# A change to a kernel

A Trainium2 kernel in raw Bass. Each change is traced through the code before it is run; then its result is given, and at the end why.

## The inputs

The reference program's inputs, by name, type and shape:

~~~text
x: float32 [16, 64, 128, 128]
L0_conv_w1: float32 [64, 64, 20, 20]
L1_conv_w_in: float32 [256, 64, 1, 1]
L1_conv_b_in: float32 [256]
L1_conv_fft_filter: float32 [256, 1, 1, 8, 5]
L1_conv_w_dw: float32 [256, 1, 7, 7]
L1_conv_b_dw: float32 [256]
L1_conv_w_out: float32 [64, 256, 1, 1]
L1_conv_b_out: float32 [64]
~~~

## The kernel

This version passes the check below. Parts that the changes do not touch are left out, as marked.

~~~python
from contextlib import ExitStack
import concourse.bass as bass
from concourse import mybir
F32 = mybir.dt.float32
ACT = mybir.ActivationFunctionType
ALU = mybir.AluOpType
B, CI, H, W = 16, 64, 128, 128
C = 256
CH = C // 128
MODES = 20
NM = MODES * MODES
KC, KP = 4, NM // 4
P = 8
PF = P * P
NJ = H // (2 * P)
R = 4
TAPS = 7
LIVE = [0, 1, 2, 3, 4, 12, 13, 14, 15]
SLOT = [0, 1, 2, 3, 4, 6, 7, 8, 9]
CONST = 5
NS = len(LIVE) + 1
NT = NS + 1
NX = NS * NJ
NZ = NT * NJ
CB = 4
BI = 8
NFAST = 96
MID0, MID1 = 44, 92
def constants():
    import numpy as np
    th = 2 * np.pi / W
    t = np.arange(-R, R + 1, dtype=np.float32)
    g = np.exp(-0.5 * t ** 2)
    g = (g / g.sum()).astype(np.float64)
    def smooth(n):
        m = np.zeros((n, n))
        for i in range(n):
            for k in range(2 * R + 1):
                m[i, min(max(i + k - R, 0), n - 1)] += g[k]
        return m
    u = np.arange(MODES)
    p = np.arange(H)
    c0, s0 = np.cos(th * np.outer(p, u)), np.sin(th * np.outer(p, u))
    c1, s1 = np.cos(th * np.outer(p + 1, u)), np.sin(th * np.outer(p + 1, u))
    basis_h = np.concatenate([c0, s0, c1, s1, np.zeros((H, NFAST - 4 * MODES))], 1)
    basis_w = np.stack([c0, -s0, -s1, -c1], 1)
    ident = np.eye(128)
    sm_c = np.concatenate([smooth(CI).T, np.zeros((CI, NFAST - CI))], 1)
    sh = smooth(H)
    mask = (np.abs(np.fft.fftfreq(W)) <= 0.25).astype(np.float64)
    sw = mask[:, None] * smooth(W)
    cu, su = np.cos(th * np.outer(p, u + 1)), np.sin(th * np.outer(p, u + 1))
    rows = [sh @ c0, -(sh @ s0), -(sh @ su), -(sh @ cu)]
    cols = [sw @ c0, sw @ s0, sw @ cu, sw @ su]
    funcs, lam = [], []
    yy, xx = np.meshgrid(np.arange(P), np.arange(P), indexing="ij")
    nk = P // 2 + 1
    for kx in range(nk):
        edge = kx in (0, P // 2)
        for ky in range(P):
            if edge and ky > P // 2:
                continue
            a = 2 * np.pi * (ky * yy + kx * xx) / P
            w = np.zeros((P, nk))
            if edge:
                w[ky, kx] += 0.5
                w[(-ky) % P, kx] += 0.5
            else:
                w[ky, kx] = 1.0
            own = edge and ky in (0, P // 2)
            n = (1.0 if own else np.sqrt(2.0)) / P
            funcs.append(np.cos(a).ravel() * n)
            lam.append(w.ravel())
            if not own:
                funcs.append(np.sin(a).ravel() * n)
                lam.append(w.ravel())
    v = np.array(funcs)
    assert v.shape == (PF, PF) and np.allclose(v @ v.T, np.eye(PF))
    lam = np.array(lam).T
    v3 = v.reshape(PF, P, P)
    rr = np.stack(rows).reshape(4, H // P, P, MODES)
    cc = np.stack(cols).reshape(4, W // P, P, MODES)[:, LIVE]
    a1 = np.einsum("fyx,ksxv->ksfyv", v3, cc)
    tab = np.zeros((len(LIVE), MODES, MODES, H // P, PF))
    for k in range(4):
        for r in range(H // P):
            tab[:, :, :, r, :] += np.einsum("yu,sfyv->suvf", rr[k, r], a1[k], optimize=True)
    tab *= 0.5 / (H * W)
    tab = tab.reshape(len(LIVE), KC, KP, 2, 4 * 2 * PF).transpose(0, 3, 2, 1, 4)
    synth = tab.reshape(len(LIVE) * 2, KP, KC * 4 * 2 * PF)
    taps = np.zeros((TAPS, TAPS, 2, P, P, 2, PF))
    for dy in range(TAPS):
        for dx in range(TAPS):
            for y in range(P):
                my = y - P // 2 + dy - TAPS // 2
                role, ry = (1, my) if my >= 0 else (0, my + P)
                for x in range(P):
                    mx = x - P // 2 + dx - TAPS // 2
                    side, rx = (1, mx) if mx >= 0 else (0, mx + P)
                    taps[dy, dx, side, y, x, role] = v3[:, ry, rx]
    taps = taps.reshape(TAPS * TAPS, 2 * PF * 2 * PF)
    eight = np.zeros((1, 128))
    eight[0, 0] = eight[0, PF] = float(P)
    out = dict(basis_h=basis_h, basis_w=basis_w.reshape(W, 4 * MODES), ident=ident,
               sm_c=sm_c, lam=np.concatenate([lam, lam], 1), synth=synth, taps=taps, eight=eight)
    return {k: np.ascontiguousarray(a, dtype=np.float32) for k, a in out.items()}, [float(a) for a in g]
def build(nc, a, gauss, out, debug=False):
    kind = "ExternalOutput" if debug else "Internal"
    op_d = nc.dram_tensor("op_scratch", (128, 2, C, PF), F32, kind=kind).ap()
    coef_d = nc.dram_tensor("coef_scratch", (B, CH, 128, 128 * NX), F32, kind=kind).ap()
    z_d = nc.dram_tensor("z_scratch", (C, 128, B, NZ), F32, kind=kind).ap()
    with ExitStack() as keep:
        def sb(name, shape):
            return keep.enter_context(nc.sbuf_tensor(name, shape, F32))
        win_t = sb("win_t", [128, 2, C])
        wout_t = sb("wout_t", [128, CH, CI])
        bias_f = sb("bias_f", [128, CH, 4, 128])
        bdw = sb("bdw", [128, CH])
        bout = sb("bout", [128, 1])
        operators(nc, a, op_d, win_t, wout_t, bias_f, bdw, bout)
        with nc.sbuf_tensor("padded", [128, KC, (B + 2 * R) * CI], F32) as whole:
            padded = whole[0:KP]
            with nc.sbuf_tensor("pair", [128, MODES, MODES, 2, B], F32) as pair:
                with nc.sbuf_tensor("w1", [CI, CI, NM], F32) as w1:
                    analyse(nc, a, pair, w1, whole)
                    mix(nc, pair[0:CI], w1)
                smooth(nc, a, pair, padded)
            coefs(nc, a, gauss, padded, win_t, bias_f, coef_d)
        mid = sb("mid", [128, CH, 2 * P, NJ])
        mid_out = sb("mid_out", [128, 2 * P, NJ])
        conv(nc, a, op_d, coef_d, z_d, mid, mid_out, wout_t, bdw, bout, out)
        project(nc, z_d, mid_out, wout_t, bdw, bout, out)
def operators(nc, a, op_d, win_t, wout_t, bias_f, bdw, bout):
    with ExitStack() as ctx:
        def sb(name, shape):
            return ctx.enter_context(nc.sbuf_tensor(name, shape, F32))
        def sem(name):
            return ctx.enter_context(nc.semaphore(name))
        ident = sb("ident", [128, 128])
        win = sb("win", [128, CH, CI])
        wout = sb("wout", [CI, C])
        wdw = sb("wdw", [128, CH, TAPS * TAPS])
        filt = sb("filt", [128, CH, P * (P // 2 + 1)])
        lam_m = sb("lam_m", [P * (P // 2 + 1), 128])
        eight = sb("eight_sb", [1, 128])
        bin_row = sb("bin_row", [1, C])
        wdw_t = sb("wdw_t", [128, C])
        filt_t = sb("filt_t", [P * (P // 2 + 1), C])
        lam = sb("lam_sb", [128, 2, C])
        taps = sb("taps_sb", [128, 2, PF // 2, 128])
        ops = [sb(f"ops{side}", [128, C, PF]) for side in range(2)]
        ps = [ctx.enter_context(nc.psum_tensor(f"op_ps{i}", [128, 2, C], F32)) for i in range(8)]
        weights_in, taps_in0, trans_done, trans_kept, lam_done, lam_kept = map(
            sem, ("weights_in", "taps_in0", "trans_done", "trans_kept", "lam_done", "lam_kept"))
        op_done, op_kept, op_stored = map(sem, ("op_done", "op_kept", "op_stored"))
        taps_v = a["taps"].rearrange("t (q o s) -> q t o s", q=4, s=128)
        zeroed = sem("zeroed")
        NSMALL = 11
        taps_in = (taps_in0, sem("taps_in1"))
        block = ctx.enter_context(nc.Block())
        @block.sync
        def _(sp):
            for dst, src in (
                (ident[:], a["ident"]),
                (win[:], a["w_in"].rearrange("(h c) i -> c h i", h=CH)),
                (wout[:], a["w_out"]),
                (wdw[:], a["w_dw"].rearrange("(h c) t -> c h t", h=CH)),
                (filt[:], a["fft_filter"].rearrange("(h c) k -> c h k", h=CH)),
                (lam_m[:], a["lam"]),
                (eight[:], a["eight"]),
                (bin_row[:], a["b_in"].rearrange("(a c) -> a c", a=1)),
                (bdw[:], a["b_dw"].rearrange("(h c) -> c h", h=CH)),
                (bout[0:CI, :], a["b_out"].rearrange("(o a) -> o a", a=1)),
                (bout[CI:128, :], a["b_out"].rearrange("(o a) -> o a", a=1)),
            ):
                with nc.allow_non_contiguous_dma(reason="a few hundred words, once"):
                    sp.dma_start(dst, src).then_inc(weights_in, 16)
            for side in range(2):
                sp.wait_ge(op_kept, 32 * (side + 1))
                sp.dma_start(op_d[:, side].rearrange("p c o -> p (c o)"), ops[side][:].rearrange("p c o -> p (c o)")).then_inc(op_stored, 16)
            sp.wait_ge(op_stored, 32)
        @block.gpsimd
        def _(pool):
            pool.wait_ge(zeroed, 3)
            for q in range(4):
                if q >= 2:
                    pool.wait_ge(op_done, 16 * (q - 1))
                pool.dma_start(taps[0:TAPS * TAPS, q % 2], taps_v[q]).then_inc(taps_in[q % 2], 16)
        @block.tensor
        def _(pe):
            pe.wait_ge(weights_in, 16 * NSMALL)
            for h in range(CH):
                cs = slice(128 * h, 128 * (h + 1))
                for e in range(2):
                    nc.tensor.matmul(ps[0][e * CI:(e + 1) * CI, 0, cs], win[:, h, :], ident[:], start=True, stop=True)
                nc.tensor.matmul(ps[1][:, 0, h * CI:(h + 1) * CI], wout[:, cs], ident[0:CI, 0:CI], start=True, stop=True)
                nc.tensor.matmul(ps[2][0:TAPS * TAPS, 0, cs], wdw[:, h, :], ident[:], start=True, stop=True)
                nc.tensor.matmul(ps[3][0:P * (P // 2 + 1), 0, cs], filt[:, h, :], ident[:], start=True, stop=True)
            nc.tensor.matmul(ps[4][:, 0, :], eight[:], bin_row[:], start=True, stop=True).then_inc(trans_done, 1)
            pe.wait_ge(trans_kept, 7)
            for k in range(2):
                nc.tensor.matmul(ps[5][:, k, :], lam_m[:], filt_t[:], start=True, stop=True).then_inc(lam_done, 1)
            for half in range(2):
                for q in range(32):
                    n = 32 * half + q
                    if n % 16 == 0:
                        pe.wait_ge(taps_in[n // 16 % 2], 16 * (n // 32 + 1))
                    if n >= 8:
                        pe.wait_ge(op_kept, n - 7)
                    elif n == 5:
                        pe.wait_ge(lam_kept, 1)
                    for k in range(2):
                        mm = nc.tensor.matmul(ps[n % 8][:, k, :], taps[:, n // 16 % 2, 2 * (n % 16) + k, :], wdw_t[:], start=True, stop=True)
                    mm.then_inc(op_done, 1)
        @block.vector
        def _(dve):
            for q in range(2):
                nc.vector.memset(taps[:, q], 0.0).then_inc(zeroed, 1)
            nc.vector.memset(wdw_t[:], 0.0).then_inc(zeroed, 1)
            dve.wait_ge(zeroed, 3)
            dve.wait_ge(trans_done, 1)
            nc.vector.memset(win_t[:], 0.0).then_inc(trans_kept, 1)
            dve.wait_ge(trans_kept, 1)
            for dst, src in ((win_t[0:CI, 0, :], ps[0][0:CI, 0, :]),
                             (win_t[CI:128, 1, :], ps[0][CI:128, 0, :]),
                             (wout_t[:], ps[1][:, 0, 0:CH * CI].rearrange("c (h o) -> c h o", h=CH)),
                             (wdw_t[0:TAPS * TAPS, :], ps[2][0:TAPS * TAPS, 0, :]),
                             (filt_t[:], ps[3][0:P * (P // 2 + 1), 0, :])):
                nc.vector.tensor_copy(dst, src).then_inc(trans_kept, 1)
            for j in range(4):
                last = nc.vector.tensor_copy(bias_f[:, :, j, :], ps[4][:, 0, :].rearrange("p (h c) -> p h c", h=CH))
            last.then_inc(trans_kept, 1)
            dve.wait_ge(lam_done, 2)
            nc.vector.tensor_copy(lam[:], ps[5][:]).then_inc(lam_kept, 1)
            dve.wait_ge(lam_kept, 1)
            for n in range(64):
                dve.wait_ge(op_done, n + 1)
                q = n % 32
                nc.vector.tensor_tensor(ops[n // 32][:, :, 2 * q:2 * q + 2].rearrange("p c k -> p k c"), ps[n % 8][:],
                                        lam[:], ALU.mult).then_inc(op_kept, 1)
def analyse(nc, a, pair, w1, space):
    IT = 8
    NL = CI // IT
    NX_IN = 4
    F4 = 4 * MODES
    Q = 32
    with ExitStack() as ctx:
        def sb(name, shape):
            return ctx.enter_context(nc.sbuf_tensor(name, shape, F32))
        def sem(name):
            return ctx.enter_context(nc.semaphore(name))
        xin = space[:].rearrange("p k n -> p (k n)")[:, 0:NX_IN * IT * W].rearrange("p (l i w) -> p l i w", l=NX_IN, i=IT)
        basis_h = sb("basis_h_sb", [H, NFAST])
        basis_w = sb("basis_w_sb", [W, 4, MODES])
        ident = sb("ident_m", [MODES, MODES])
        cols = sb("cols", [W, 4, IT, 4, MODES])
        xh = sb("xh", [MODES, NL, IT, MODES])
        col_ps = [ctx.enter_context(nc.psum_tensor(f"col_ps{i}", [W, 4, NFAST], F32)) for i in range(4)]
        xh_ps = [ctx.enter_context(nc.psum_tensor(f"xh_ps{i}", [128, IT, MODES], F32)) for i in range(2)]
        raw_ps = [ctx.enter_context(nc.psum_tensor(f"raw_ps{i}", [CI, MODES // 2, MODES], F32)) for i in range(2)]
        full, pair = pair, pair[0:CI]
        zeros_set = sem("zeros_set")
        raw = pair[:, :, :, 1, :]
        raw_v = raw.rearrange("i (h u) v b -> i h u v b", h=2)
        combined, turned = sem("combined"), sem("turned")
        basis_in, w1_in = sem("basis_in"), sem("w1_in")
        x_in = [sem(f"x_in{t}") for t in range(NX_IN)]
        rows_summed = sem("rows_summed")
        cols_act, cols_dve = sem("cols_act"), sem("cols_dve")
        modes_done = sem("modes_done")
        xh_kept = sem("xh_kept")
        raw_done = sem("raw_done")
        raw_kept = sem("raw_kept")
        block = ctx.enter_context(nc.Block())
        @block.sync
        def _(sp):
            sp.dma_start(basis_h[:], a["basis_h"]).then_inc(basis_in, 16)
            sp.dma_start(basis_w[:], a["basis_w"].rearrange("w (k v) -> w k v", k=4)).then_inc(basis_in, 16)
            sp.dma_start(ident[:], a["ident"][0:MODES, 0:MODES]).then_inc(basis_in, 16)
            for b in range(B):
                for t in range(NL):
                    n = b * NL + t
                    sp.wait_ge(rows_summed, 2 * n + 2)
                    sp.dma_start(xin[:, n % NX_IN], a["x"][b, t * IT:(t + 1) * IT].rearrange("i h w -> h i w"))\
                      .then_inc(x_in[n % NX_IN], 16)
                if b == 1:
                    sp.dma_start(w1[:], a["w1"].rearrange("i o u v -> i o (u v)")).then_inc(w1_in, 16)
            sp.wait_ge(w1_in, 16)
        @block.gpsimd
        def _(pool):
            nc.gpsimd.memset(full[CI:128, :, :, 0, :], 0.0).then_inc(zeros_set, 1)
            pool.wait_ge(zeros_set, 1)
        @block.tensor
        def _(pe):
            pe.sem_inc(rows_summed, 2 * NX_IN)
            pe.sem_inc(modes_done, 2)
            pe.sem_inc(raw_done, 2)
            pe.wait_ge(basis_in, 48)
            with pe.Fori(0, B) as b:
                for half in range(2):
                    for t in range(4 * half, 4 * half + 4):
                        pe.wait_ge(x_in[t % NX_IN], b * (NL // NX_IN * 16) + (t // NX_IN + 1) * 16)
                        for g in range(2):
                            pe.wait_ge((cols_act, cols_dve)[g], b * NL + t + 1)
                            for k in range(4):
                                mm = nc.tensor.matmul(col_ps[2 * (t % 2) + g][:, k, :], xin[:, t % NX_IN, 4 * g + k, :], basis_h[:],
                                                      start=True, stop=True)
                            mm.then_inc(rows_summed, 1)
                    for s in (cols_act, cols_dve):
                        pe.wait_ge(s, b * NL + 4 * half + 6)
                    pe.wait_ge(xh_kept, b * 2 + half + 1)
                    for k in range(4):
                        for t in range(4):
                            mm = nc.tensor.matmul(xh_ps[half][Q * t:Q * t + MODES], basis_w[:, k, :], cols[:, t, :, k, :],
                                                  start=k == 0, stop=k == 3, skip_group_check=True)
                    mm.then_inc(modes_done, 1)
                pe.wait_ge(xh_kept, b * 2 + 4)
                for h in range(2):
                    pe.wait_ge(raw_kept, b * 2 + h + 1)
                    pe.sem_inc(turned, 1)
                    for ul in range(MODES // 2):
                        u = h * (MODES // 2) + ul
                        mm = nc.tensor.transpose(raw_ps[h][:, ul], xh[:, :, :, u].rearrange("v t i -> v (t i)"), ident[:])
                    mm.then_inc(raw_done, 1)
        def copy_cols(copy, eng, b, half, g, kept):
            eng.wait_ge(modes_done, b * 2 + half + 1)
            for t in range(4 * half, 4 * half + 4):
                eng.wait_ge(rows_summed, b * (2 * NL) + 2 * t + g + 1 + 2 * NX_IN)
                copy(cols[:, t % 4, 4 * g:4 * g + 4].rearrange("w i k u -> w i (k u)"),
                     col_ps[2 * (t % 2) + g][:, :, 0:F4]).then_inc(kept, 1)
        @block.scalar
        def _(act):
            act.sem_inc(cols_act, 2)
            act.sem_inc(raw_kept, 2)
            with act.Fori(0, B) as b:
                for half in range(2):
                    copy_cols(nc.scalar.copy, act, b, half, 0, cols_act)
                for h in range(2):
                    act.wait_ge(raw_done, b * 2 + h + 3)
                    dst = raw_v[:, h, :, :, bass.ds(b, 1)].rearrange("i u v b -> i u (v b)")
                    nc.scalar.copy(dst, raw_ps[h][:]).then_inc(raw_kept, 1)
        @block.vector
        def _(dve):
            dve.sem_inc(cols_dve, 2)
            dve.sem_inc(xh_kept, 2)
            with dve.Fori(0, B) as b:
                for half in range(2):
                    copy_cols(nc.vector.tensor_copy, dve, b, half, 1, cols_dve)
                    dve.wait_ge(modes_done, b * 2 + half + 3)
                    if half == 0:
                        dve.wait_ge(raw_done, b * 2 + 2)
                    for t in range(4):
                        last = nc.vector.tensor_copy(xh[:, 4 * half + t], xh_ps[half][Q * t:Q * t + MODES])
                    last.then_inc(xh_kept, 1)
            dve.wait_ge(raw_kept, 2 * B + 2)
            zero, rest, back = slice(0, 1), slice(1, MODES), slice(MODES - 1, 0, -1)
            for u, nu in ((zero, zero), (rest, back)):
                for v, nv in ((zero, zero), (rest, back)):
                    last = nc.vector.tensor_tensor(pair[:, u, v, 0, :], raw[:, nu, nv, :], raw[:, u, v, :], ALU.add)
            last.then_inc(combined, 1)
            dve.wait_ge(combined, 1)
            nc.vector.scalar_tensor_tensor(raw.rearrange("i u v b -> i (u v) b"), raw.rearrange("i u v b -> i (u v) b"), -2.0,
                                           pair[:, :, :, 0, :].rearrange("i u v b -> i (u v) b"), ALU.mult, ALU.add)
def mix(nc, pair, w1):
    with ExitStack() as ctx:
        def sb(name, shape):
            return ctx.enter_context(nc.sbuf_tensor(name, shape, F32))
        def sem(name):
            return ctx.enter_context(nc.semaphore(name))
        w_at = sb("w_at", [CI, 2, MODES, CI])
        sums = sb("sums", [CI, 2, MODES, 2, B])
        mix_ps = [ctx.enter_context(nc.psum_tensor(f"mix_ps{i}", [128, MODES // 2, 2, B], F32)) for i in range(2)]
        at_act, at_dve, sums_ready, mix_begun = map(sem, ("at_act", "at_dve", "sums_ready", "mix_begun"))
        mix_done = sem("mix_done")
        mix_kept = sem("mix_kept")
        block = ctx.enter_context(nc.Block())
        HO = CI // 2
        @block.gpsimd
        def _(pool):
            with pool.Fori(0, MODES // 2) as h:
                for k in range(2):
                    pool.wait_ge(mix_done, 2 * h + k + 1)
                    nc.gpsimd.tensor_copy(sums[:, k].rearrange("i v k b -> i v (k b)"),
                                          pair[:, bass.ds(2 * h + k, 1)].rearrange("i a v k b -> i (a v) (k b)"))\
                      .then_inc(sums_ready, 1)
        @block.scalar
        def _(act):
            with act.Fori(0, MODES // 2) as h:
                for k in range(2):
                    act.wait_ge(mix_done, 2 * h + k + 1)
                    nc.scalar.copy(w_at[:, k, :, 0:HO].rearrange("i v o -> i o v"),
                                   w1[:, 0:HO, bass.ds((2 * h + k) * MODES, MODES)]).then_inc(at_act, 1)
        @block.tensor
        def _(pe):
            pe.sem_inc(mix_done, 2)
            with pe.Fori(0, MODES // 2) as h:
                for k in range(2):
                    pe.wait_ge(at_act, 2 * h + k + 1)
                    pe.wait_ge(at_dve, 2 * h + k + 1)
                    pe.wait_ge(sums_ready, 2 * h + k + 1)
                    pe.wait_ge(mix_kept, 2 * h + k + 1)
                    pe.sem_inc(mix_begun, 1)
                    for v in range(MODES):
                        mm = nc.tensor.matmul(mix_ps[k][(v % 2) * CI:(v % 2 + 1) * CI, v // 2].rearrange("o k b -> o (k b)"),
                                              w_at[:, k, v, :], sums[:, k, v].rearrange("i k b -> i (k b)"),
                                              start=True, stop=True)
                    mm.then_inc(mix_done, 1)
        @block.vector
        def _(dve):
            dve.sem_inc(mix_kept, 2)
            def copy_w(h, k):
                dve.wait_ge(mix_done, 2 * h + k + 1)
                nc.vector.tensor_copy(w_at[:, k, :, HO:CI].rearrange("i v o -> i o v"),
                                      w1[:, HO:CI, bass.ds((2 * h + k) * MODES, MODES)]).then_inc(at_dve, 1)
            def keep(h, k):
                dve.wait_ge(mix_done, 2 * h + k + 3)
                for odd in range(2):
                    last = nc.vector.tensor_copy(
                        pair[:, bass.ds(2 * h + k, 1), odd::2, :, :].rearrange("o a v k b -> o (a v) (k b)"),
                        mix_ps[k][odd * CI:(odd + 1) * CI].rearrange("o v k b -> o v (k b)"))
                last.then_inc(mix_kept, 1)
            copy_w(0, 0)
            copy_w(0, 1)
            with dve.Fori(0, MODES // 2 - 1) as h:
                for k in range(2):
                    keep(h, k)
                    copy_w(h + 1, k)
            keep(MODES // 2 - 1, 0)
            keep(MODES // 2 - 1, 1)
            dve.wait_ge(mix_kept, MODES + 2)
            zero, rest, back = slice(0, 1), slice(1, MODES), slice(MODES - 1, 0, -1)
            for u, nu in ((zero, zero), (rest, back)):
                for v, nv in ((zero, zero), (rest, back)):
                    nc.vector.tensor_tensor(pair[:, u, v, 0, :], pair[:, u, v, 0, :], pair[:, nu, nv, 1, :], ALU.add)
def smooth(nc, a, pair, padded):
    with ExitStack() as ctx:
        def sb(name, shape):
            return ctx.enter_context(nc.sbuf_tensor(name, shape, F32))
        def sem(name):
            return ctx.enter_context(nc.semaphore(name))
        sm_c = sb("sm_c_sb", [128, NFAST])
        ps = [ctx.enter_context(nc.psum_tensor(f"chan_ps{i}", [128, 4, 128], F32)) for i in range(8)]
        smc_in, smc_zero, chan_done, kept_act, kept_dve, padding = map(
            sem, ("smc_in", "smc_zero", "chan_done", "kept_act", "kept_dve", "padding"))
        images = padded.rearrange("m k (b o) -> m k b o", o=CI)
        mixed = pair[:].rearrange("o u v k b -> o (u v) k b")
        block = ctx.enter_context(nc.Block())
        @block.sync
        def _(sp):
            sp.dma_start(sm_c[0:CI, :], a["sm_c"]).then_inc(smc_in, 16)
        @block.gpsimd
        def _(pool):
            nc.gpsimd.memset(sm_c[CI:128, :], 0.0).then_inc(smc_zero, 1)
        @block.tensor
        def _(pe):
            pe.wait_ge(smc_in, 16)
            pe.wait_ge(smc_zero, 1)
            for n in range(4 * KC):
                if n >= 8:
                    pe.wait_ge((kept_act, kept_dve)[n % 2], (n - 8) // 2 + 1)
                for b in range(4):
                    mm = nc.tensor.matmul(ps[n % 8][0:KP, b, 0:NFAST],
                                          mixed[:, (n // 4) * KP:(n // 4 + 1) * KP, 0, 4 * (n % 4) + b],
                                          sm_c[:], start=True, stop=True)
                mm.then_inc(chan_done, 1)
        def keep(copy, eng, kept, n):
            eng.wait_ge(chan_done, n + 1)
            b0 = R + 4 * (n % 4)
            copy(images[:, n // 4, b0:b0 + 4, :], ps[n % 8][0:KP, :, 0:CI]).then_inc(kept, 1)
        @block.scalar
        def _(act):
            for n in range(0, 4 * KC, 2):
                keep(nc.scalar.copy, act, kept_act, n)
        @block.vector
        def _(dve):
            for n in range(1, 4 * KC, 2):
                keep(nc.vector.tensor_copy, dve, kept_dve, n)
            dve.wait_ge(kept_act, 2 * KC)
            dve.wait_ge(kept_dve, 2 * KC)
            for edge, own in ((slice(0, R), R), (slice(B + R, B + 2 * R), B + R - 1)):
                nc.vector.tensor_copy(images[:, :, edge, :],
                                      images[:, :, own, :].unsqueeze(2).broadcast_to([KP, KC, R, CI])).then_inc(padding, 1)
            dve.wait_ge(padding, 2)
def coefs(nc, a, gauss, padded, win_t, bias_f, coef_d):
    NCH = 2 * len(LIVE)
    PIECE = 4 * 2 * PF
    QN = 2
    NY, NC = QN * NCH, 4 * QN * NCH
    STEPS = B // (2 * QN)
    with ExitStack() as ctx:
        def sb(name, shape):
            return ctx.enter_context(nc.sbuf_tensor(name, shape, F32))
        def sem(name):
            return ctx.enter_context(nc.semaphore(name))
# ... lines 495 to 499 left out
        y_ps = [ctx.enter_context(nc.psum_tensor(f"y_ps{i}", [128, PIECE], F32)) for i in range(4)]
        c_ps = [ctx.enter_context(nc.psum_tensor(f"c_ps{i}", [128, 4, 128], F32)) for i in range(4)]
# ... lines 502 to 511 left out
        block = ctx.enter_context(nc.Block())
        @block.sync
        def _(sp):
            with sp.Fori(0, STEPS) as i:
                for n in range(NCH):
                    sp.wait_ge(y_done, i * NY + QN * (n - 1) + NY)
                    sp.dma_start(synth[:, n % 2], a["synth"][n].rearrange("m (k p) -> m k p", k=KC)).then_inc(synth_in[n % 2], 16)
        @block.gpsimd
        def _(pool):
            with pool.Fori(0, STEPS) as i:
                for e in range(2 * QN):
                    for h in range(CH):
                        pool.wait_ge(c_kept, i * NC + (2 * e + h + 1) * NCH + 4)
                        pool.dma_start(coef_d[bass.ds(2 * QN * i + e, 1), h].rearrange("b p n -> p (b n)"),
                                       st[h][:].rearrange("p c s j -> p (c s j)")).then_inc(stored[h], 16)
                        if (e, h) != (0, 0):
                            pool.wait_ge(stored[1 - h], i * (2 * QN * 16) + (e + h) * 16)
                            pool.sem_inc(st_free[1 - h], 1)
                pool.wait_ge(stored[CH - 1], (i + 1) * (2 * QN * 16))
                pool.sem_inc(st_free[CH - 1], 1)
        @block.tensor
        def _(pe):
            pe.sem_inc(y_done, NY)
            pe.sem_inc(c_done, NC)
            with pe.Fori(0, STEPS) as i:
                pe.wait_ge(now_ready, i + 1)
                for n in range(NCH):
                    pe.wait_ge(synth_in[n % 2], i * 16 * (NCH // 2) + 16 * (n // 2) + 16)
                    for q in range(QN):
                        m = QN * n + q
                        pe.wait_ge(y_kept, i * NY + m + 1)
                        for k in range(KC):
                            mm = nc.tensor.matmul(y_ps[m % 4][:], now[:, k, q * 128:(q + 1) * 128], synth[:, n % 2, k, :],
                                                  start=k == 0, stop=k == KC - 1)
                        mm.then_inc(y_done, 1)
                pe.wait_ge(y_kept, (i + 1) * NY + 4)
                for e in range(2 * QN):
                    for h in range(CH):
                        for n in range(NCH):
                            m = (2 * e + h) * NCH + n
                            pe.wait_ge(c_kept, i * NC + m + 1)
                            for j in range(4):
                                mm = nc.tensor.matmul(c_ps[m % 4][:, j, :], y[:, e // 2, n, j * 128:(j + 1) * 128],
                                                      win_t[:, e % 2, h * 128:(h + 1) * 128], start=True, stop=True)
                            mm.then_inc(c_done, 1)
        @block.scalar
        def _(act):
            act.sem_inc(y_kept, 4)
            with act.Fori(0, STEPS) as i:
                act.wait_ge(y_done, i * NY + NY)
                act.wait_ge(smoothed, (i + 1) * (2 * R + 1))
                nc.scalar.copy(now[:], coming[:]).then_inc(now_ready, 1)
                act.wait_ge(c_done, (i + 1) * NC)
                for m in range(NY):
                    act.wait_ge(y_done, i * NY + m + 1 + NY)
                    nc.scalar.copy(y[:, m % QN, m // QN, :], y_ps[m % 4][:]).then_inc(y_kept, 1)
        @block.vector
        def _(dve):
            def smooth_batch(i, addr):
                for t in range(2 * R + 1):
                    src = padded[:, :, addr(t * CI)]
                    if t == 0:
                        step = nc.vector.tensor_scalar(coming[:], src, gauss[0], None, ALU.mult)
                    else:
                        dve.wait_ge(smoothed, i * (2 * R + 1) + t)
                        step = nc.vector.scalar_tensor_tensor(coming[:], src, gauss[t], coming[:], ALU.mult, ALU.add)
                    step.then_inc(smoothed, 1)
            def keep_coefs(i):
                for e in range(2 * QN):
                    for h in range(CH):
                        dve.wait_ge(st_free[h], 2 * QN * i + e + 1)
                        for n in range(NCH):
                            m = (2 * e + h) * NCH + n
                            dve.wait_ge(c_done, i * NC + m + 1 + NC)
                            j = 4 * (n % 2)
                            nc.vector.tensor_tensor(st[h][:, :, SLOT[n // 2], j:j + 4].rearrange("p c j -> p j c"),
                                                    c_ps[m % 4][:], bias_f[:, h], ALU.add).then_inc(c_kept, 1)
            smooth_batch(0, lambda off: slice(off, off + QN * 128))
            dve.sem_inc(c_kept, 4)
            for h in range(CH):
                dve.sem_inc(st_free[h], 1)
            for h in range(CH):
                for j in range(0, NJ, 4):
                    nc.vector.tensor_copy(st[h][:, :, CONST, j:j + 4].rearrange("p c j -> p j c"), bias_f[:, h])\
                      .then_inc(const_set, 1)
            with dve.Fori(0, STEPS - 1) as i:
                dve.wait_ge(now_ready, i + 1)
                smooth_batch(i + 1, lambda off: bass.ds((i + 1) * (QN * 128) + off, QN * 128))
                keep_coefs(i)
            keep_coefs(STEPS - 1)
def first_row(n):
    return n - P // 2 if n >= P // 2 else n - P // 2 + 2 * P
def product_out(nc, ps, zt, n, q, wout_t):
    for h in range(CH):
        for e in range(2):
            mm = nc.tensor.matmul(ps[e * CI:(e + 1) * CI, 0:4 * NZ].rearrange("o (x n) -> o x n", x=4),
                                  wout_t[:, h, :], zt[:, h, 4 * q:4 * q + 4, e, :], start=h == 0, stop=h == CH - 1)
    return mm
def place(nc, img, ps, n, q, bout):
    groups = img[:, first_row(n)::2 * P, :].rearrange("p j (g x) -> p x g j", x=4)
    src = ps[:, 0:4 * NZ].rearrange("p (x t j) -> p x t j", x=4, t=NT)
# ... lines 613 to 616 left out
    for ts, dst in pieces:
        last = nc.vector.tensor_scalar(dst, src[:, :, ts, :], bout[:, 0:1], None, ALU.add)
    return last
def spread_mid(nc, pool, img, mid_out, mid_set):
    for n in range(2 * P):
        nc.gpsimd.tensor_copy(img[:, first_row(n)::2 * P, MID0:MID1],
                              mid_out[:, n].unsqueeze(2).broadcast_to([128, NJ, MID1 - MID0])).then_inc(mid_set, 1)
def conv(nc, a, op_d, coef_d, z_d, mid, mid_out, wout_t, bdw, bout, out):
    NCB = C // CB
    BG = 4
    NG = BI // BG
    PER = CB * NG
    SLOTS = 2 * P
    RUNS = NCB // SLOTS
    HALF = SLOTS // 2 * CB
    NB = 4
    ZB = 4
# ... lines 634 to 636 left out
    with ExitStack() as ctx:
        def sb(name, shape):
            return ctx.enter_context(nc.sbuf_tensor(name, shape, F32))
        def sem(name):
            return ctx.enter_context(nc.semaphore(name))
        def bank(name):
            return ctx.enter_context(nc.psum_tensor(name, [128, 512], F32))
        xs = [sb(f"xs{i}", [128, BI, CB, NX]) for i in range(2)]
        xsh = [sb(f"xsh{i}", [128, BI, CB, NS, NJ + 1]) for i in range(2)]
        op = [sb(f"op{i}", [128, 2, CB, PF]) for i in range(2)]
        z = sb("z_st", [128, 2, CB, BI, NT, NJ])
        z_top = sb("z_top", [32, 2, CB, BI, NT, NJ])
# ... lines 649 to 663 left out
        img_free = sem("first_free")
        flat_in, mid_step, mid_act, mid_done, mid_kept, mid_set = map(
            sem, ("flat_in", "mid_step", "mid_gelu", "mid_done", "mid_kept", "mid_spread"))
        z_v = z_d.rearrange("(h c) x b n -> c h x b n", h=CH)
        flat = zt[0][:, 0].rearrange("c x b n -> c (x b n)")[:, 0:CH * 4 * PF]\
            .rearrange("c (h r s x) -> c h r s x", h=CH, r=2, s=2)
        by_role = sb("by_role", [128, CH, 2, P])
        bin_col = sb("bin_col", [128, CH])
        block = ctx.enter_context(nc.Block())
        def channel(i, s, group):
            return (i - group * RUNS) * HALF + s // 2 * CB + s % 2 * 128
        def load_row(eng, i, n):
            eng.wait_ge(o_done, i * (4 * P) + 2 * n + 2)
            for h in range(CH):
                src = z_v[:, h, n % (2 * P) * P:(n % (2 * P) + 1) * P, bass.ds(2 * i + n // (2 * P) * 2, 2)]
                eng.dma_start(zt[n % ZB][:, h], src).then_inc(z_in[n % ZB], 16)
        @block.sync
        def _(sp):
            for r in range(4):
                sp.sem_inc(stored[r], 32)
            def load(i, s, c, group):
# ... lines 685 to 691 left out
                sp.dma_start(op[k][:, :, c:c + 2].rearrange("p s c o -> p s (c o)"),
                             op_d[:, :, bass.ds(first, 2)].rearrange("p s c o -> p s (c o)"))\
                  .then_inc(xs_in[2 * k + c // 2], 16)
            def store(i, s, c, group):
                for kept in (z_act, z_dve):
                    sp.wait_ge(kept, i * (SLOTS * CB * 2) + 2 * (s * CB + c + 1) + 2 + NB)
                dst = z_d[bass.ds(channel(i, s, group) + c, 2), :, group * BI:(group + 1) * BI].rearrange("c p b n -> p c (b n)")
                for part, src in ((slice(0, 32), z_top), (slice(32, 128), z)):
                    sp.dma_start(dst[part], src[part, s % 2, c:c + 2].rearrange("p c b t j -> p c (b t j)"))\
                      .then_inc(stored[s % 2 * 2 + c // 2], 16)
# ... lines 702 to 726 left out
        def _(pe):
            pe.sem_inc(z_done, 2 * PER)
            def run(i, group):
                for s in range(SLOTS):
                    k = s % 2
                    for c in range(CB):
                        if c % 2 == 0:
                            pe.wait_ge(xs_in[2 * k + c // 2], i * (SLOTS // 2 * 32) + s // 2 * 32 + 32)
                        pe.wait_ge(up_done, i * (SLOTS * CB) + s * CB + c + 1)
                        pe.wait_ge(down_done, i * (SLOTS * CB) + s * CB + c + 1)
                        for g in range(NG):
                            pe.wait_ge((z_act, z_dve)[g], i * (SLOTS * CB * 2) + 2 * (s * CB + c) + 2)
                            tile = ps[(c * NG + g) % NB][:, 0:BG * NT * (NJ + 1)].rearrange("p (b t j) -> p b t j", b=BG, t=NT)
                            bs = slice(g * BG, (g + 1) * BG)
                            nat = xs[k][:, bs, c, :].rearrange("p b (s j) -> p b s j", s=NS)
                            for side, ts in ((0, slice(1, NT)), (1, slice(0, NS))):
                                nc.tensor.matmul(tile[0:PF, :, ts, :], op[k][:, side, c, :], xsh[k][:, bs, c],
                                                 start=side == 0, stop=side == 1, skip_group_check=True)
                                mm = nc.tensor.matmul(tile[PF:128, :, ts, 0:NJ], op[k][:, side, c, :], nat,
                                                      start=side == 0, stop=side == 1, skip_group_check=True)
                            mm.then_inc(z_done, 1)
                        if group == 1 and (s, c) in row_at:
                            n = row_at[s, c]
                            pe.wait_ge(gelu_done, (i - RUNS) * (4 * P) + 2 * n + 2)
                            for q in range(2):
                                pe.wait_ge(o_kept, (i - RUNS) * (4 * P) + 2 * n + q + 1)
                                product_out(nc, o_ps[(2 * n + q) % 4], zt[n % ZB], n, q, wout_t).then_inc(o_done, 1)
            with pe.Fori(0, RUNS) as i:
                run(i, 0)
            pe.sem_inc(o_done, 2 * ZB)
            pe.wait_ge(mid_act, CH)
            for e in range(2):
                for h in range(CH):
                    mm = nc.tensor.matmul(o_ps[3][e * CI:(e + 1) * CI, 0:128], wout_t[:, h, :],
                                          mid[:, h].rearrange("c n j -> c (n j)"), start=h == 0, stop=h == CH - 1)
            mm.then_inc(mid_done, 1)
            with pe.Fori(RUNS, 2 * RUNS) as i:
                run(i, 1)
        def shift(copy, eng, i, s, c, done, up):
# ... lines 766 to 769 left out
            if up:
                copy(xsh[k][0:PF, :, c, :, 1:NJ + 1], nat[PF:128]).then_inc(done, 1)
            else:
                copy(xsh[k][PF:128, :, c, :, 0:NJ], nat[0:PF]).then_inc(done, 1)
        def keep_channel(copy, eng, kept, i, s, c, g):
            if c % 2 == 0:
                eng.wait_ge(stored[s % 2 * 2 + c // 2], i * (SLOTS // 2 * 32) + 32 * (s // 2) + 32)
            tile = ps[(c * NG + g) % NB][:, 0:BG * NT * (NJ + 1)].rearrange("p (b t j) -> p b t j", b=BG, t=NT)
            bs = slice(g * BG, (g + 1) * BG)
            eng.wait_ge(z_done, i * (SLOTS * PER) + s * PER + c * NG + g + 1 + 2 * PER)
            copy(z[:, s % 2, c, bs], tile[:, :, :, 0:NJ]).then_inc(kept, 1)
            copy(z_top[:, s % 2, c, bs], tile[0:32, :, :, 1:NJ + 1]).then_inc(kept, 1)
        @block.scalar
        def _(act):
            act.sem_inc(z_act, NB)
            act.wait_ge(zero_set, 4)
            for c in range(CB):
                shift(nc.scalar.copy, act, 0, 0, c, up_done, True)
            def run(i, group, last):
                for s in range(SLOTS):
                    for c in range(CB):
                        if group == 1 and (s, c) in row_at:
                            n = row_at[s, c]
                            act.wait_ge(z_in[n % ZB], (i - RUNS) * (2 * P // ZB * 32) + 32 * (n // ZB) + 32)
                            for h in range(CH):
                                v = zt[n % ZB][:, h].rearrange("c x b n -> c (x b n)")
                                nc.scalar.activation(v, v, ACT.Gelu, bias=bdw[:, h:h + 1]).then_inc(gelu_done, 1)
                            if not (last and n + ZB - 1 >= 2 * P):
                                load_row(act, i - RUNS, n + ZB - 1)
                        keep_channel(nc.scalar.copy, act, z_act, i, s, c, 0)
                        if not (last and s + 1 == SLOTS):
                            shift(nc.scalar.copy, act, i, s + 1, c, up_done, True)
            with act.Fori(0, RUNS) as i:
                run(i, 0, False)
            act.wait_ge(mid_step, 4 * CH + 2)
            for h in range(CH):
                v = mid[:, h].rearrange("c n j -> c (n j)")
                nc.scalar.activation(v, v, ACT.Gelu, bias=bdw[:, h:h + 1]).then_inc(mid_act, 1)
            with act.Fori(RUNS, 2 * RUNS - 1) as i:
                run(i, 1, False)
            run(2 * RUNS - 1, 1, True)
        @block.vector
        def _(dve):
            dve.sem_inc(z_dve, NB)
            for k in range(2):
                nc.vector.memset(xsh[k][0:PF, :, :, :, 0], 0.0).then_inc(zero_set, 1)
                nc.vector.memset(xsh[k][PF:128, :, :, :, NJ], 0.0).then_inc(zero_set, 1)
            dve.wait_ge(zero_set, 4)
            for c in range(CB):
                shift(nc.vector.tensor_copy, dve, 0, 0, c, down_done, False)
            def run(i, group, last):
                for s in range(SLOTS):
                    for c in range(CB):
                        keep_channel(nc.vector.tensor_copy, dve, z_dve, i, s, c, 1)
                        if not (last and s + 1 == SLOTS):
                            shift(nc.vector.tensor_copy, dve, i, s + 1, c, down_done, False)
                        if group == 1 and (s, c) in row_at:
                            n = row_at[s, c]
                            if n == 0:
                                dve.wait_ge(img_free, i - (RUNS - 1))
                            for q in range(2):
                                dve.wait_ge(o_done, (i - RUNS) * (4 * P) + 2 * n + q + 1 + 2 * ZB)
                                place(nc, img, o_ps[(2 * n + q) % 4], n, q, bout).then_inc(o_kept, 1)
            with dve.Fori(0, RUNS) as i:
                run(i, 0, False)
            dve.wait_ge(mid_done, 1)
            nc.vector.tensor_scalar(mid_out[:].rearrange("p n j -> p (n j)"), o_ps[3][:, 0:128], bout[:, 0:1], None, ALU.add)\
              .then_inc(mid_kept, 1)
            dve.wait_ge(mid_kept, 1)
            dve.sem_inc(o_kept, 4)
            dve.sem_inc(img_free, 1)
            with dve.Fori(RUNS, 2 * RUNS - 1) as i:
                run(i, 1, False)
            run(2 * RUNS - 1, 1, True)
        @block.gpsimd
        def _(pool):
            for h in range(CH):
                for role in range(2):
                    for side in range(2):
                        pool.dma_start(flat[:, h, role, side], op_d[role * PF, side, h * 128:(h + 1) * 128]).then_inc(flat_in, 16)
            with nc.allow_non_contiguous_dma(reason="256 words, once"):
                pool.dma_start(bin_col[:], a["b_in"].rearrange("(h c) -> c h", h=CH)).then_inc(flat_in, 16)
            pool.wait_ge(flat_in, 16 * (CH * 4 + 1))
            for h in range(CH):
                nc.gpsimd.tensor_tensor(by_role[:, h], flat[:, h, :, 0, ::P], flat[:, h, :, 1, ::P], ALU.add).then_inc(mid_step, 1)
            pool.wait_ge(mid_step, CH)
            for h in range(CH):
                nc.gpsimd.tensor_scalar(by_role[:, h], by_role[:, h], bin_col[:, h:h + 1], float(P), ALU.mult, ALU.mult).then_inc(mid_step, 1)
            pool.wait_ge(mid_step, 2 * CH)
            def both(role, h):
                return by_role[:, h, role].unsqueeze(2).broadcast_to([128, P, NJ])
            for h in range(CH):
                for tile in range(2):
                    nc.gpsimd.tensor_tensor(mid[:, h, tile * P:(tile + 1) * P], both(0, h), both(1, h), ALU.add).then_inc(mid_step, 1)
            pool.wait_ge(mid_step, 4 * CH)
            nc.gpsimd.tensor_copy(mid[:, :, P // 2:P, 0], by_role[:, :, 1, P // 2:P]).then_inc(mid_step, 1)
            nc.gpsimd.tensor_copy(mid[:, :, 0:P // 2, NJ - 1], by_role[:, :, 0, 0:P // 2]).then_inc(mid_step, 1)
            pool.wait_ge(mid_kept, 1)
            spread_mid(nc, pool, img, mid_out, mid_set)
            pool.wait_ge(mid_set, 2 * P)
            with pool.Fori(0, RUNS) as i:
                pool.wait_ge(o_kept, i * (4 * P) + 4 * P + 4)
                pool.dma_start(out[bass.ds(2 * i, 2)].rearrange("b o h w -> (b o) (h w)"),
                               img[:].rearrange("p h w -> p (h w)")).then_inc(img_stored, 16)
                pool.wait_ge(img_stored, i * 16 + 16)
                pool.sem_inc(img_free, 1)
def project(nc, z_d, mid_out, wout_t, bdw, bout, out):
    NL = 2 * P
    ZB = 4
    b0 = B - BI
    with ExitStack() as ctx:
        def sb(name, shape):
            return ctx.enter_context(nc.sbuf_tensor(name, shape, F32))
        def sem(name):
            return ctx.enter_context(nc.semaphore(name))
        zt = [sb(f"last_zt{i}", [128, CH, P, 2, NZ]) for i in range(ZB)]
        img = [sb(f"last_img{i}", [128, H, W]) for i in range(2)]
        ps = [ctx.enter_context(nc.psum_tensor(f"o_ps{i}", [128, 512], F32)) for i in range(8)]
# ... lines 888 to 893 left out
        block = ctx.enter_context(nc.Block())
        z_v = z_d.rearrange("(h c) x b n -> c h x b n", h=CH)
        @block.sync
        def _(sp):
            with sp.Fori(0, BI // 4) as i:
                for k in range(2):
                    for n in range(NL):
                        m = k * NL + n
                        sp.wait_ge(o_done, i * (4 * NL) + 2 * m + 2)
                        for h in range(CH):
                            src = z_v[:, h, n * P:(n + 1) * P, bass.ds(4 * i + (b0 + 2 * k), 2)]
                            sp.dma_start(zt[m % ZB][:, h], src).then_inc(z_in[m % ZB], 16)
        @block.gpsimd
        def _(pool):
            for k in range(2):
                spread_mid(nc, pool, img[k], mid_out, mid_set)
            pool.wait_ge(mid_set, 4 * P)
            with pool.Fori(0, BI // 4) as i:
                for k in range(2):
                    pool.wait_ge(o_kept, i * (4 * NL) + (k + 1) * 2 * NL + 8)
                    pool.dma_start(out[bass.ds(4 * i + (b0 + 2 * k), 2)].rearrange("b o h w -> (b o) (h w)"),
                                   img[k][:].rearrange("p h w -> p (h w)")).then_inc(stored, 16)
                    pool.wait_ge(stored, i * 32 + 16 * (k + 1))
                    pool.sem_inc(img_free[k], 1)
        @block.scalar
        def _(act):
            with act.Fori(0, BI // 4) as i:
                for m in range(2 * NL):
                    act.wait_ge(z_in[m % ZB], i * (2 * NL // ZB * 32) + 32 * (m // ZB) + 32)
                    for h in range(CH):
                        v = zt[m % ZB][:, h].rearrange("c x b n -> c (x b n)")
                        nc.scalar.activation(v, v, ACT.Gelu, bias=bdw[:, h:h + 1]).then_inc(act_done, 1)
        @block.tensor
        def _(pe):
            pe.sem_inc(o_done, 2 * ZB)
            with pe.Fori(0, BI // 4) as i:
                for m in range(2 * NL):
                    pe.wait_ge(act_done, i * (4 * NL) + 2 * m + 2)
                    for q in range(2):
                        n = 2 * m + q
                        pe.wait_ge(o_kept, i * (4 * NL) + n + 1)
                        product_out(nc, ps[n % 8], zt[m % ZB], m, q, wout_t).then_inc(o_done, 1)
        @block.vector
        def _(dve):
            dve.sem_inc(o_kept, 8)
            for k in range(2):
                dve.sem_inc(img_free[k], 1)
            with dve.Fori(0, BI // 4) as i:
                for k in range(2):
                    dve.wait_ge(img_free[k], i + 1)
                    for n in range(NL):
                        for q in range(2):
                            m = 2 * (k * NL + n) + q
                            dve.wait_ge(o_done, i * (4 * NL) + m + 1 + 2 * ZB)
                            place(nc, img[k], ps[m % 8], n, q, bout).then_inc(o_kept, 1)
NAMES = {"x": "x", "w1": "L0_conv_w1", "w_in": "L1_conv_w_in", "b_in": "L1_conv_b_in",
         "fft_filter": "L1_conv_fft_filter", "w_dw": "L1_conv_w_dw", "b_dw": "L1_conv_b_dw",
         "w_out": "L1_conv_w_out", "b_out": "L1_conv_b_out"}
DEBUG = False
def kernel(**inputs):
# ... lines 954 to 964 left out
    for k, v in {**given, **tables}.items():
        arrays[f"in_{k}"] = v
        aps[k] = nc.dram_tensor(f"in_{k}", v.shape, F32, kind="ExternalInput").ap()
    out = nc.dram_tensor("out", (B, CI, H, W), F32, kind="ExternalOutput").ap()
# ... lines 969 to 972 left out
~~~

## The check

Each version is built for the chip and then run in the instruction-level simulator with its race detector on. The run must end, and the outputs must be finite and agree with the reference within bounds. A version can fail by a data race, a semaphore race, a deadlock, NaN or inf, wrong values, a read of memory that it has not written, or a refusal by the build. The simulator fills memory that was never written with NaN and refuses most reads of bytes that still belong to an earlier tile.

## Change 1, to the kernel above

~~~diff
--- before.py
+++ after.py
@@ -117,20 +117,21 @@
         bias_f = sb("bias_f", [128, CH, 4, 128])
         bdw = sb("bdw", [128, CH])
         bout = sb("bout", [128, 1])
-        operators(nc, a, op_d, win_t, wout_t, bias_f, bdw, bout)
         with nc.sbuf_tensor("padded", [128, KC, (B + 2 * R) * CI], F32) as whole:
             padded = whole[0:KP]
-            with nc.sbuf_tensor("pair", [128, MODES, MODES, 2, B], F32) as pair:
-                with nc.sbuf_tensor("w1", [CI, CI, NM], F32) as w1:
-                    analyse(nc, a, pair, w1, whole)
+            with nc.sbuf_tensor("region", [128, CI * NM], F32) as region, nc.semaphore("op1_stored") as op1_stored:
+                operators(nc, a, op_d, region, op1_stored, win_t, wout_t, bias_f, bdw, bout)
+                with nc.sbuf_tensor("pair", [128, MODES, MODES, 2, B], F32) as pair:
+                    w1 = region[0:CI].rearrange("i (o m) -> i o m", o=CI)
+                    analyse(nc, a, pair, w1, whole, op1_stored)
                     mix(nc, pair[0:CI], w1)
-                smooth(nc, a, pair, padded)
+                    smooth(nc, a, pair, padded)
             coefs(nc, a, gauss, padded, win_t, bias_f, coef_d)
         mid = sb("mid", [128, CH, 2 * P, NJ])
         mid_out = sb("mid_out", [128, 2 * P, NJ])
         conv(nc, a, op_d, coef_d, z_d, mid, mid_out, wout_t, bdw, bout, out)
         project(nc, z_d, mid_out, wout_t, bdw, bout, out)
-def operators(nc, a, op_d, win_t, wout_t, bias_f, bdw, bout):
+def operators(nc, a, op_d, region, op1_stored, win_t, wout_t, bias_f, bdw, bout):
     with ExitStack() as ctx:
         def sb(name, shape):
             return ctx.enter_context(nc.sbuf_tensor(name, shape, F32))
@@ -147,12 +148,12 @@
         wdw_t = sb("wdw_t", [128, C])
         filt_t = sb("filt_t", [P * (P // 2 + 1), C])
         lam = sb("lam_sb", [128, 2, C])
-        taps = sb("taps_sb", [128, 2, PF // 2, 128])
-        ops = [sb(f"ops{side}", [128, C, PF]) for side in range(2)]
+        ops = [sb("ops0", [128, C, PF])[:], region[:, 0:C * PF].rearrange("p (c o) -> p c o", c=C)]
+        taps = region[:, C * PF:C * PF + PF * 128].rearrange("p (a o m) -> p a o m", a=2, m=128)
         ps = [ctx.enter_context(nc.psum_tensor(f"op_ps{i}", [128, 2, C], F32)) for i in range(8)]
         weights_in, taps_in0, trans_done, trans_kept, lam_done, lam_kept = map(
             sem, ("weights_in", "taps_in0", "trans_done", "trans_kept", "lam_done", "lam_kept"))
-        op_done, op_kept, op_stored = map(sem, ("op_done", "op_kept", "op_stored"))
+        op_done, op_kept, op0_stored = map(sem, ("op_done", "op_kept", "op0_stored"))
         taps_v = a["taps"].rearrange("t (q o s) -> q t o s", q=4, s=128)
         zeroed = sem("zeroed")
         NSMALL = 11
@@ -175,10 +176,13 @@
             ):
                 with nc.allow_non_contiguous_dma(reason="a few hundred words, once"):
                     sp.dma_start(dst, src).then_inc(weights_in, 16)
-            for side in range(2):
-                sp.wait_ge(op_kept, 32 * (side + 1))
-                sp.dma_start(op_d[:, side].rearrange("p c o -> p (c o)"), ops[side][:].rearrange("p c o -> p (c o)")).then_inc(op_stored, 16)
-            sp.wait_ge(op_stored, 32)
+            sp.wait_ge(op_kept, 32)
+            sp.dma_start(op_d[:, 0].rearrange("p c o -> p (c o)"), ops[0].rearrange("p c o -> p (c o)")).then_inc(op0_stored, 16)
+            sp.wait_ge(op0_stored, 16)
+        @block.scalar
+        def _(act):
+            act.wait_ge(op_kept, 64)
+            act.dma_start(op_d[:, 1].rearrange("p c o -> p (c o)"), ops[1].rearrange("p c o -> p (c o)")).then_inc(op1_stored, 16)
         @block.gpsimd
         def _(pool):
             pool.wait_ge(zeroed, 3)
@@ -238,7 +242,7 @@
                 q = n % 32
                 nc.vector.tensor_tensor(ops[n // 32][:, :, 2 * q:2 * q + 2].rearrange("p c k -> p k c"), ps[n % 8][:],
                                         lam[:], ALU.mult).then_inc(op_kept, 1)
-def analyse(nc, a, pair, w1, space):
+def analyse(nc, a, pair, w1, space, op1_stored):
     IT = 8
     NL = CI // IT
     NX_IN = 4
@@ -283,7 +287,8 @@
                     sp.wait_ge(rows_summed, 2 * n + 2)
                     sp.dma_start(xin[:, n % NX_IN], a["x"][b, t * IT:(t + 1) * IT].rearrange("i h w -> h i w"))\
                       .then_inc(x_in[n % NX_IN], 16)
-                if b == 1:
+                if b == 4:
+                    sp.wait_ge(op1_stored, 16)
                     sp.dma_start(w1[:], a["w1"].rearrange("i o u v -> i o (u v)")).then_inc(w1_in, 16)
             sp.wait_ge(w1_in, 16)
         @block.gpsimd
~~~

### Trace

1. Hunks in order.
 - build: `operators` moves inside `with whole` and a new `region` [128, 25600] with semaphore `op1_stored`. `w1` becomes a view of `region[0:CI]`. `smooth` now runs while `region` is held, and `coefs` stays outside it.
 - operators: `ops[0]` is a private tensor taken as an access pattern, `ops[1]` is `region` columns 0 to 16383, and `taps` is the columns after. `op_stored` becomes `op0_stored`.
 - sync: stores only side 0 and waits 16. A new scalar program stores side 1, counted by `op1_stored`, with no wait in that block.
 - analyse: takes `op1_stored`. The `w1` load moves from `b == 1` to `b == 4`, behind `sp.wait_ge(op1_stored, 16)`.

2. Shapes inside `region`. C*PF = 256*64 = 16384 words for `ops[1]`. PF*128 = 8192 words for `taps`, split as `a=2, m=128`, so o = 32. The old tensor was [128, 2, PF // 2, 128], which is [128, 2, 32, 128], the same. The last word used is 24576 of 25600, so neither view leaves the tensor, and the two share no column. `w1` is 64 partitions of 64*400 = 25600 words, the shape of the old [CI, CI, NM]. Each view has the same strides within a partition as its old tensor, so matmul, memset and DMA operands keep their form.

3. Is an access pattern accepted where a tensor stood? `w1[:]` and `w1[:, 0:HO, bass.ds(...)]` now index an access pattern. The kernel already does both: `padded = whole[0:KP]` is sliced again in `coefs`, and `raw_v[:, h, :, :, bass.ds(b, 1)]` puts a dynamic slice on a rearranged one. `ops[0].rearrange` follows `[:]` in its definition, and `ops[1]` is already a pattern. Each later dim steps inside one partition. Nothing illegal is found here.

4. Space in operators, in bytes per partition.
 - Kept: 2048 + 512 + 4096 + 8 + 4 = 6668.
 - `whole`: 4*1536*4 = 24576. `region`: 102400.
 - Local: ident, win, lam_m, eight 4*512 = 2048; wdw 392; filt 320; wout, bin_row, wdw_t, filt_t 4*1024 = 4096; lam 2048; ops0 65536. Together 74440.
 - Total 208084. The Trainium skill's page on SBUF gives about 208 KiB usable, so about 4,700 bytes remain. Rounding a few small tensors up to 32 bytes costs well under 200. It fits.

5. Space in later stages. In analyse: 6668 + 24576 + 102400 + pair 51200 + (384 + 320 + 80 + 10240 + 5120 = 16144) = 200988. In mix: 184844 + 15360 = 200204. In smooth: 184844 + 384 = 185228. `region` is gone before `coefs`, whose load is unchanged.

6. Is `ops[1]` complete when scalar stores it? `act.wait_ge(op_kept, 64)`. Vector increments `op_kept` once per n over 64 trips, n = 0..31 for side 0 and 32..63 for side 1. The value 64 comes only after the last multiply, and no other engine increments it. Sync's `wait_ge(op_kept, 32)` covers n = 31, all of side 0. Each writer's increment is attached to its own instruction, so both stores read finished data.

7. Can `taps` or `ops[1]` collide within operators? The memsets write `taps[:, q]` and count `zeroed` to 3; pool waits 3 before loading. For q = 2 pool waits `op_done` 16, so the PE reads n = 0..15 of slot 0 are done; for q = 3 it waits 32. The PE waits `taps_in[n // 16 % 2]` at 16*(n//32+1). None of this changed, and step 2 shows that `ops[1]` writes stay off `taps` columns.

8. What outlives the operators block? Only the side 1 store. Its source is `region` and its semaphore `op1_stored`, both opened outside `operators` and closed after `smooth`. Side 0 reads `ops0`, whose space is released and then taken by `pair` and analyse's tensors; `sp.wait_ge(op0_stored, 16)` holds sync until that store has landed. The small loads are closed by PE's `wait_ge(weights_in, 16 * NSMALL)`, with 11 loads still in the list.

9. Does anything write `region` before the side 1 store has read it? In analyse, pool clears `full[CI:128, ...]`, which is `pair`. Sync loads `xin`, which is `whole`, 4*8*128 = 4096 of 6144 words. `cols` and `xh` are their own tensors. The sole writer of `region` is the `w1` load, directly after `sp.wait_ge(op1_stored, 16)`. The page on DMA states that the full 16 means all data landed, so the source has been read by then. One DMA increments this semaphore, thus no other increment can satisfy the wait. The load also overwrites old `taps` columns; their PE readers n up to 63 precede `op_kept` 64, which precedes the store.

10. Could the later `w1` load stall? At b = 4 sync waits for a DMA that scalar already issued in the previous block, and that DMA needs nothing from analyse. PE waits on `x_in`, never on `w1_in`. Before it sync's loads for b = 0..3 are issued as before. The last line `sp.wait_ge(w1_in, 16)` still ends sync's program, so `mix` reads a full `w1`. No cycle appears.

11. Is `op_d` side 1 written before it is read? The readers are in `conv`: sync's `op` load and pool's `flat` load. Sync observed `op1_stored` at 16 in analyse, and several blocks end between that point and `conv`. The order holds.

12. New neighbours on scalar. Operators had no scalar program; now it has a wait and a DMA start. The page on DMA allows plain copies from ACT, and `load_row` issues them there too. Per partition the transfer is one 65536-byte row, so the count is far from the limit of 65,535 descriptors per engine. Analyse's scalar copies touch `cols` and `pair`, not `region`.

13. Unwritten memory: `w1` uses partitions 0 to 63 only, all written by the load, and `mix` reads no others. `smooth` still reads `pair` with upper partitions cleared for k = 0. No new name is read before a write.

14. Weighing. No fault was found. The riskiest new access is the `w1` load over `region` while the side 1 store may still be reading it; `sp.wait_ge(op1_stored, 16)` closes that. The next risk is space, at 208084 of about 212,800 bytes. Omitted parts of `coefs` and `conv` do not touch the new names in what is printed. The forecast is a pass.

Verdict before the run: it passes the check (chance of passing: 88 in 100).

### Result

The version passed the check.

## Why change 1 passed

A near version failed with a semaphore race:

~~~text
SemaphoreRace: Activation (I-69) increments semaphore 100:op_stored from 16 to 32 and is not ordered after SP (I-434)'s wait for it >= 16, which can be met by SP (I-64) (incremented it to 16) and also by this update: on hardware the wait may pass after either.
~~~

From that version to this one (the hunks that bear on the fault; 3 others are left out):

~~~diff
--- before.py
+++ after.py
@@ -154,5 +154,5 @@
         weights_in, taps_in0, trans_done, trans_kept, lam_done, lam_kept = map(
             sem, ("weights_in", "taps_in0", "trans_done", "trans_kept", "lam_done", "lam_kept"))
-        op_done, op_kept = sem("op_done"), sem("op_kept")
+        op_done, op_kept, op0_stored = map(sem, ("op_done", "op_kept", "op0_stored"))
         taps_v = a["taps"].rearrange("t (q o s) -> q t o s", q=4, s=128)
         zeroed = sem("zeroed")
@@ -178,10 +178,10 @@
                     sp.dma_start(dst, src).then_inc(weights_in, 16)
             sp.wait_ge(op_kept, 32)
-            sp.dma_start(op_d[:, 0].rearrange("p c o -> p (c o)"), ops[0].rearrange("p c o -> p (c o)")).then_inc(op_stored, 16)
-            sp.wait_ge(op_stored, 16)
+            sp.dma_start(op_d[:, 0].rearrange("p c o -> p (c o)"), ops[0].rearrange("p c o -> p (c o)")).then_inc(op0_stored, 16)
+            sp.wait_ge(op0_stored, 16)
         @block.scalar
         def _(act):
             act.wait_ge(op_kept, 64)
-            act.dma_start(op_d[:, 1].rearrange("p c o -> p (c o)"), ops[1].rearrange("p c o -> p (c o)")).then_inc(op_stored, 16)
+            act.dma_start(op_d[:, 1].rearrange("p c o -> p (c o)"), ops[1].rearrange("p c o -> p (c o)")).then_inc(op1_stored, 16)
         @block.gpsimd
         def _(pool):
@@ -289,5 +289,5 @@
                       .then_inc(x_in[n % NX_IN], 16)
                 if b == 4:
-                    sp.wait_ge(op_stored, 32)
+                    sp.wait_ge(op1_stored, 16)
                     sp.dma_start(w1[:], a["w1"].rearrange("i o u v -> i o (u v)")).then_inc(w1_in, 16)
             sp.wait_ge(w1_in, 16)
~~~

The change lets the side 1 store, issued by `act.dma_start(op_d[:, 1]...)`, outlive the operators block, so two stores on two queues can be in flight when sync makes its wait. Sync must know that the side 0 store has landed, because the space of `ops0` is released to analyse's tensors. It must later know that the side 1 store has read `region`, because `w1` is loaded over it.

The near version counted both stores in `op_stored`. Its message names the pair: SP's wait for 16 can be met by SP's own update and by Activation's update from 16 to 32. Nothing orders Activation's store after SP's wait or after SP's update that the wait counted, since `act.wait_ge(op_kept, 64)` looks at neither.

Here each store has its own semaphore with a single increment: `sp.wait_ge(op0_stored, 16)` can be met only by side 0, and `sp.wait_ge(op1_stored, 16)` before the `w1` load only by side 1.

The rule comes from the message, and the Trainium skill's DMA page agrees: only the full 16 means landed, and two DMAs in flight on one semaphore can fill each other's count. In the kernel before the change both stores came from sync, which waited for 32, the sum of both. No run of the near version on a chip is shown.

The trace in hindsight. The forecast was right. Step 9 states the point for side 1: one DMA increments `op1_stored`, "thus no other increment can satisfy the wait". Step 8 found the matching wait for side 0, though without saying that its semaphore too has a single increment.

Step 10 is incomplete in "sync's loads for b = 0..3 are issued as before": the test `if b == 4:` follows the inner loop, so the loads of b = 0..4, 40 in all, precede the wait.

The space totals recount to 208084, 200988, 200204 and 185228. Step 11 rested on the ordering at block ends, which the printed lines do not define; the pass settles that doubt for the simulator, and the build, which the pass includes, settles the space margin of step 4.

To carry over. When a change moves one of two DMA stores to another queue and lets it outlive its block, check that every wait reads a semaphore whose count only the intended store can reach, or that every other increment of it is ordered after the wait or after the increments that the wait counts.
